# Residual channel mixing, Scharr edge filter, two convolutions, group and batch norm

A Trainium2 kernel in Tile, and a series of changes to it. Each change is traced through the code, then its result is given.

The main loop walks `step` and four quarters `q`. In each quarter it runs `Layer3`, `Layer2` and `Front` for every image whose index `i = step - at - NS * b` is in range, then `Gram`, then `tick()`, which advances every generator in `chains` by one segment. `Gram` accumulates a channel product in PSUM, and `gram_chain` turns it into the mixing matrix and coefficients left in `lead[b]`. `Front` mixes, normalizes, filters and stores to `x2_d`; `Layer2` reloads that, convolves and keeps `x3`; `Layer3` convolves again, stores `y_d` and collects the sums for the final batch-norm loop. `InOrder` keeps the wrapped engines' instructions in program order, and waits between engines and DMAs follow from the order in which the code accesses each tile.

## The inputs

The reference program's inputs, by name, type and shape:

~~~text
x: float32 [16, 64, 128, 128]
L0_conv_conv_w: float32 [64, 64]
L2_conv_W: float32 [64, 64, 3, 3]
L2_conv_b: float32 [64]
L3_conv_w_bin: float32 [64, 64, 3, 3]
L3_conv_w1x1: float32 [64, 64, 1, 1]
L3_conv_b1x1: float32 [64]
L3_conv_gamma: float32 [64]
L3_conv_beta: float32 [64]
~~~

## The kernel

This version passes the check below.

~~~python
from contextlib import ExitStack
import numpy as np
import concourse.bass as bass
import concourse.tile as tile
from concourse import mybir
from concourse._compat import with_exitstack
F32 = mybir.dt.float32
AF = mybir.ActivationFunctionType
ALU = mybir.AluOpType
AX = mybir.AxisListType
B, C, H, W = 16, 64, 128, 128
P = 128
HW = H * W
HH = H // 2
NP = H // 2
R = 8
NS = HH // R
EARLY = 3
CP = 4
GN_EPS = 1e-5
BN_EPS = 1e-5
TO_SLOTS = [(0, 0, 1, 0), (0, 1, 0, 0), (0, 1, 1, 1), (1, 0, 0, 1), (1, 0, 1, 2), (1, 1, 0, 2)]
TO_PAIRS = [(0, 0, 0, 1), (0, 0, 1, 0), (0, 1, 0, 0), (1, 0, 1, 2), (1, 1, 0, 2), (1, 1, 1, 1)]
PLANE = NP * W
def single(table, n):
    for o in range(2):
        planes = [i for m, i, half, _ in table if (m, half) == (n, o)]
        if len(planes) == 1:
            return o, planes[0]
NAMES = [("I", P), ("same", P), ("hsame", P), ("gavg", P), ("gmean", P), ("bnavg", P), ("Id", C), ("q", 1),
         ("keep0", 1), ("keep1", 1), ("lower", 1), ("upper", 1)]
AT = {}
K_END = 0
for _n, _w in NAMES:
    AT[_n] = (K_END, K_END + _w)
    K_END += _w
class InOrder:
    def __init__(self, tc, engine):
        self.tc, self.engine = tc, engine
    def __getattr__(self, name):
        call = getattr(self.engine, name)
        def ordered(*args, **kwargs):
            return self.tc.keep_in_program_order(call(*args, **kwargs))
        return ordered
def constants():
    k = np.zeros((P, K_END), np.float32)
    p = np.arange(P)
    ch = p % C
    def put(name, a):
        k[:, AT[name][0]:AT[name][1]] = a
    same = ch[:, None] == ch[None, :]
    pair = ch[:, None] // 2 == ch[None, :] // 2
    put("I", np.eye(P))
    put("same", same)
    put("hsame", 0.5 * same)
    put("gavg", 0.25 * pair)
    put("gmean", pair / (2.0 * HW))
    put("bnavg", (ch[:, None] == (p // 2)[None, :]) / (B * HW))
    put("Id", ch[:, None] == np.arange(C)[None, :])
    put("q", 0.25)
    put("keep0", (~((ch >= C // 4) & (ch < C // 2)))[:, None])
    put("keep1", (~(ch < C // 4))[:, None])
    put("lower", (p < C)[:, None])
    put("upper", (p >= C)[:, None])
    return k
@with_exitstack
def tile_kernel(ctx: ExitStack, tc: tile.TileContext, x, cw_h, w2_t, b2, wbin_t, w1_t, b1, gamma, beta, consts, out):
    nc = tc.nc
    pe, dve, act, sp, pool = (InOrder(tc, e) for e in (nc.tensor, nc.vector, nc.scalar, nc.sync, nc.gpsimd))
    PSUM = bass.MemoryType.PSUM
    cpool = ctx.enter_context(tc.tile_pool(name="cpool", bufs=1))
    dram = ctx.enter_context(tc.tile_pool(name="dram", bufs=1, space=bass.MemoryType.DRAM))
    small = ctx.enter_context(tc.tile_pool(name="small", bufs=4))
    kc = cpool.tile([P, K_END], F32, name="kc")
    nc.sync.dma_start(kc, consts)
    def k(name):
        return kc[:, AT[name][0]:AT[name][1]]
    def load_const(src, shape, name):
        t = cpool.tile(shape, F32, name=name)
        nc.sync.dma_start(t, src)
        return t
    cwh = load_const(cw_h, [P, C], "cwh")
    b2_sb = load_const(b2, [P, 1], "b2_sb")
    b1_sb = load_const(b1, [P, 1], "b1_sb")
    gamma_sb = load_const(gamma, [P, 1], "gamma_sb")
    beta_sb = load_const(beta, [P, 1], "beta_sb")
    bn_sum = cpool.tile([P, B * NS], F32, name="bn_sum")
    bn_sq = cpool.tile([P, B * NS], F32, name="bn_sq")
    x2_d = [dram.tile([W + 2 * C * PLANE + W], F32, name=f"x2_d{b}") for b in range(B)]
    x3_d = [dram.tile([C * HW], F32, name=f"x3_d{b}") for b in range(B)]
    y_d = [dram.tile([C * HW], F32, name=f"y_d{b}") for b in range(B)]
    def flat(ap):
        return ap.rearrange("p j w -> p (j w)")
    def halves(d, h, r0, n):
        v = d[0:C * HW].rearrange("(c r) -> c r", r=HW)
        return v[:, (h * HH + r0) * W:(h * HH + r0 + n) * W]
    def pairs(d, s):
        return d.rearrange("(c j s w) -> c j s w", j=NP, s=2, w=W)[:, :, s, :]
    def planes(d, shift=0):
        return d[W + shift:W + shift + 2 * C * PLANE].rearrange("(p j w) -> p j w", j=NP, w=W)
    with ExitStack() as ph:
        wpool = ph.enter_context(tc.tile_pool(name="wpool", bufs=1))
        xin = ph.enter_context(tc.tile_pool(name="xin", bufs=2))
        work = ph.enter_context(tc.tile_pool(name="work", bufs=2))
        ring = ph.enter_context(tc.tile_pool(name="ring", bufs=2))
        stp = ph.enter_context(tc.tile_pool(name="stp", bufs=2))
        ps_two = ph.enter_context(tc.tile_pool(name="ps_two", bufs=2, space=PSUM))
        ps_one = ph.enter_context(tc.tile_pool(name="ps_one", bufs=1, space=PSUM))
        ps_po = ph.enter_context(tc.tile_pool(name="ps_po", bufs=1, space=PSUM))
        ps_g = ph.enter_context(tc.tile_pool(name="ps_g", bufs=1, space=PSUM))
        ps_sm = ph.enter_context(tc.tile_pool(name="ps_sm", bufs=1, space=PSUM))
        def sv(name, n=1):
            return small.tile([P, n], F32, tag=name, name=name)
        def cols(o):
            return slice(o * C, (o + 1) * C)
        last = [1]
        def small_product(dst, wt, src):
            for o in (1 - last[0], last[0]):
                pe.matmul(dst[cols(o)], wt[:, cols(o)], src, start=True, stop=True)
            last[0] = o
        bank = ps_sm.tile([P, 512], F32, name="bank")
        turn = [0]
        def sm(n, rows=P):
            if n > 8:
                return bank[0:rows, P:P + n]
            turn[0] = (turn[0] + 1) % 16
            return bank[0:rows, 8 * turn[0]:8 * turn[0] + n]
        xw = wpool.tile([P, W // 2, C + 1, 2], F32, name="xw")
        nc.gpsimd.memset(xw[:, :, C, :], 1.0)
        xh = wpool.tile([P, 3, R + 2, W + 2], F32, name="xh")
        nc.gpsimd.memset(xh, 0.0)
        junk = wpool.tile([P, R * W], mybir.dt.bfloat16, name="junk")
        wbd = wpool.tile([P, P], F32, name="wbd")
        nc.gpsimd.memset(wbd, 0.0)
        w2 = wpool.tile([P, 3, 3, P], F32, name="w2")
        w3 = wpool.tile([P, 3, 3, P], F32, name="w3")
        nc.gpsimd.memset(w2, 0.0)
        nc.gpsimd.memset(w3, 0.0)
        for slot, i, o, ky in TO_SLOTS:
            nc.scalar.dma_start(w2[i * C:(i + 1) * C, slot, :, o * C:(o + 1) * C], w2_t[:, ky])
        w0 = wpool.tile([P, P], F32, name="w0")
        nc.gpsimd.memset(w0, 0.0)
        wb = work.tile([P, R + 1, W + 2], F32, tag="u", name="wb")
        wb = flat(wb)[0:C, 0:9 * C].rearrange("p (y x c) -> p y x c", y=3, x=3)
        w1 = work.tile([P, R, W + 2], F32, tag="e", name="w1", bufs=1)[0:C, 0, 0:C]
        nc.scalar.dma_start(wb, wbin_t)
        nc.scalar.dma_start(w1, w1_t)
        for ky in range(3):
            pw = sm(3 * C, rows=C).rearrange("p (k c) -> p k c", k=3)
            for kx in range(3):
                nc.tensor.matmul(pw[:, kx, :], wb[:, ky, kx, :], w1, start=True, stop=True)
            for slot, i, o, kk in TO_PAIRS:
                if kk == ky:
                    nc.vector.tensor_copy(w3[i * C:(i + 1) * C, slot, :, o * C:(o + 1) * C], pw)
        packed = {}
        for name, w, table in (("pk2", w2, TO_SLOTS), ("pk3", w3, TO_PAIRS)):
            nc.vector.tensor_add(w[:, 2], w[:, 0], w[:, 1])
            packed[name] = wpool.tile([P, 2, C], F32, name=name)
            for n in range(2):
                o, i = single(table, n)
                for kx, half in ((1, i), (0, 1 - i)):
                    nc.vector.tensor_copy(
                        packed[name][half * C:(half + 1) * C, n], w[i * C:(i + 1) * C, n, kx, o * C:(o + 1) * C]
                    )
        diffs, twins = {}, {}
        for name in ("d2", "d3"):
            diffs[name] = wpool.tile([P, 2, CP, W + 2], F32, name=name)
            nc.gpsimd.memset(diffs[name], 0.0)
            twins[name] = wpool.tile([P, 2, CP, W + 2], F32, name=f"q{name}")
            nc.gpsimd.memset(twins[name], 0.0)
        chains = []
        def tick():
            for c in list(chains):
                if next(c, chains) is chains:
                    chains.remove(c)
        def rstd(mE, eps):
            me = sv("me", 2)
            dve.tensor_copy(me, mE)
            nv = sv("nv")
            dve.scalar_tensor_tensor(nv, me[:, 0:1], me[:, 0:1], me[:, 1:2], op0=ALU.mult, op1=ALU.subtract)
            var = sv("var")
            dve.tensor_scalar(var, nv, -1.0, eps, op0=ALU.mult, op1=ALU.add)
            sd = sv("sd")
            act.activation(sd, var, AF.Sqrt)
            yield
            r0 = sv("r0")
            dve.reciprocal(r0, sd)
            e = sv("e")
            dve.scalar_tensor_tensor(e, var, r0, r0, op0=ALU.mult, op1=ALU.mult)
            dve.tensor_scalar(e, e, -0.5, 1.5, op0=ALU.mult, op1=ALU.add)
            r = sv("r")
            dve.tensor_mul(r, r0, e)
            return r, me[:, 0:1]
        def coefficients(st, put):
            s2 = sv("s2", 2)
            dve.tensor_reduce(s2, st, axis=AX.X, op=ALU.add)
            yield
            pm = sm(2)
            small_product(pm, k("gmean"), s2)
            yield
            r, mean = yield from rstd(pm, GN_EPS)
            co = sv("co", 2)
            dve.tensor_copy(co[:, 0:1], r)
            dve.scalar_tensor_tensor(co[:, 1:2], mean, -1.0, r, op0=ALU.mult, op1=ALU.mult)
            put(co)
        lead = {}
        def gram_chain(b, pg):
            gs = stp.tile([P, C + 1], F32, tag="gs", name=f"gs_{b}", bufs=1)
            dve.tensor_copy(gs, pg)
            if b > 1:
                yield
            gd = sm(C + 1)
            small_product(gd, k("same"), gs)
            yield
            g = stp.tile([P, C + 1], F32, tag="g", name=f"g_{b}", bufs=1)
            dve.tensor_scalar_mul(g, gd, 1.0 / HW)
            mu = g[:, C:C + 1]
            st = sv("st0", 2)
            dve.tensor_copy(st[:, 0:1], mu)
            junk0 = stp.tile([P, C], F32, tag="junk0", name=f"junk0_{b}", bufs=1)
            dve.scalar_tensor_tensor(
                junk0, g[:, 0:C], 1.0, k("Id"), op0=ALU.mult, op1=ALU.mult, accum_out=st[:, 1:2]
            )
            if b > 1:
                yield
            pm = sm(2)
            small_product(pm, k("gavg"), st)
            yield
            r, mean = yield from rstd(pm, GN_EPS)
            vv = sv("vv", 5)
            dve.tensor_scalar_mul(vv[:, 0:1], mu, -1.0)
            dve.tensor_sub(vv[:, 1:2], mu, mean)
            dve.tensor_copy(vv[:, 2:3], mu)
            dve.tensor_sub(vv[:, 3:4], mu, mean)
            dve.tensor_scalar_mul(vv[:, 4:5], mean, -1.0)
            if b > 1:
                yield
            pr = sm(2 * P, rows=2)
            pe.matmul(pr[:, 0:P], vv[:, 0:2], k("hsame"), start=True, stop=True)
            pe.matmul(pr[:, P:2 * P], vv[:, 2:4], k("hsame"), start=True, stop=True)
            yield
            rw = stp.tile([2, 2 * P], F32, tag="rw", name=f"rw_{b}", bufs=1)
            dve.tensor_copy(rw, pr)
            if b > 1:
                yield
            pc = sm(C)
            pe.matmul(pc, rw[:, 0:P], rw[:, P:P + C], start=True, stop=True)
            yield
            cs = stp.tile([P, 2, C], F32, tag="cs", name=f"cs_{b}", bufs=1)
            for s in range(2):
                dve.tensor_add(cs[:, s, :], pc, g[:, 0:C])
            rc = stp.tile([P, C], F32, tag="rc", name=f"rc_{b}", bufs=1)
            dve.tensor_scalar(rc, cwh, r, 0.5, op0=ALU.mult, op1=ALU.mult)
            csf = cs.rearrange("p s c -> p (s c)")
            if b > 1:
                yield
            pq = sm(C)
            small_product(pq, csf, rc)
            yield
            r2 = sv("r2")
            dve.tensor_mul(r2, r, r)
            for s in range(2):
                rows = slice(s * C, (s + 1) * C)
                dve.tensor_scalar_mul(wbd[rows, rows], pq[rows], r2[rows])
            ad = stp.tile([P, C], F32, tag="ad", name=f"ad_{b}", bufs=1)
            dve.scalar_tensor_tensor(ad, pq, r2, k("Id"), op0=ALU.mult, op1=ALU.add)
            abd = stp.tile([P, P], F32, tag="abd", name=f"abd_{b}", bufs=EARLY + 3)
            dve.tensor_add(abd, wbd, k("I"))
            if b > 1:
                yield
            pd = sm(C + 3)
            small_product(pd[:, 0:C], csf, ad)
            small_product(pd[:, C:C + 2], abd, vv[:, 2:4])
            small_product(pd[:, C + 2:C + 3], wbd, vv[:, 4:5])
            yield
            pp = stp.tile([P, 2, C], F32, tag="pp", name=f"pp_{b}", bufs=1)
            for s in range(2):
                dve.tensor_mul(pp[:, s, :], pd[:, 0:C], ad)
            av = sv("av", 3)
            dve.tensor_copy(av, pd[:, C:C + 3])
            if b > 1:
                yield
            pk = sm(1)
            small_product(pk, pp.rearrange("p s c -> p (s c)"), k("q"))
            yield
            bias = sv("bias")
            dve.tensor_copy(bias, av[:, 2:3])
            st1 = sv("st1", 2)
            dve.tensor_add(st1[:, 0:1], av[:, 0:1], bias)
            t = sv("t1")
            dve.scalar_tensor_tensor(t, av[:, 1:2], av[:, 1:2], pk, op0=ALU.mult, op1=ALU.subtract)
            dve.scalar_tensor_tensor(
                st1[:, 1:2], st1[:, 0:1], st1[:, 0:1], t, op0=ALU.mult, op1=ALU.subtract
            )
            if b > 1:
                yield
            pm = sm(2)
            small_product(pm, k("gavg"), st1)
            yield
            r, mean = yield from rstd(pm, GN_EPS)
            co = stp.tile([P, 4], F32, tag="co1", name=f"co1_{b}", bufs=EARLY + 3)
            dve.tensor_copy(co[:, 0:1], r)
            dve.tensor_sub(co[:, 1:2], bias, mean)
            dve.tensor_mul(co[:, 1:2], co[:, 1:2], r)
            dve.reciprocal(co[:, 2:3], r)
            dve.tensor_copy(co[:, 3:4], mean)
            lead[b] = abd, co
        class Gram:
            first, last = 0, NS + 1
            def __init__(self, b):
                self.b, self.xr, self.w = b, {}, 0
            def at(self, i, q):
                b = self.b
                CG = C // 8
                if i < NS:
                    if q == 0 and i != 1:
                        for m in range(i + (1 if i == 2 else 2) if i else 0, min(i + 3, NS)):
                            t = xin.tile([P, CG, W], F32, tag="xr", name=f"xr_{b}_{m}", bufs=3)
                            sp.dma_start(t, x[b].rearrange("c h w -> h c w")[:, m * CG:(m + 1) * CG, :])
                            self.xr[m] = t
                    if q == 3 and i > 0:
                        for m in (0, 1) if i == 1 else (i,):
                            act.copy(
                                xw[:, :, m * CG:(m + 1) * CG, :].rearrange("p w c t -> p c w t"),
                                self.xr.pop(m).rearrange("p c (w t) -> p c w t", t=2),
                            )
                    return
                n = 4 * (i - NS) + q
                if n == 0:
                    self.pg = ps_g.tile([P, CP, W], F32, tag="g", name=f"pg_{b}")[:, 0, 0:C + 1]
                for _ in range(22 if n < 4 else 20 if n < 6 else 0):
                    w = self.w
                    s = w % 2
                    pe.matmul(
                        self.pg[s * C:(s + 1) * C, :], xw[:, w // 2, 0:C, s], xw[:, w // 2, :, s],
                        start=(w < 2), stop=(w >= W - 2),
                    )
                    last[0] = s
                    self.w += 1
                if n == 6:
                    chains.append(gram_chain(b, self.pg))
        lo, hi = slice(0, C), slice(C, P)
        coefs2, coefs3 = {}, {}
        class Front:
            first, last = -3, NS
            def __init__(self, b):
                self.b, self.xs, self.po, self.x2 = b, {}, {}, {}
                self.st = stp.tile([P, 2, NS], F32, tag="st2", name=f"st2_{b}")
            def chunk(self, i):
                return xh[:, (self.b * NS + i) % 3]
            def normalized(self, dst, src, rows=slice(0, P)):
                act.activation(dst, src, AF.Identity, bias=self.co[rows, 1:2], scale=self.co[rows, 0:1])
            def load(self, i):
                b = self.b
                t = xin.tile([P, R, W], F32, tag="x", name=f"x_{b}_{i}")
                for h in range(2):
                    sp.dma_start(flat(t[h * C:(h + 1) * C]), halves(x[b].rearrange("c h w -> (c h w)"), h, i * R, R))
                self.xs[i] = t
            def mix(self, i, g):
                po = ps_po.tile([P, CP, W], F32, tag="po", name=f"po_{self.b}_{i}_{g}")
                small_product(po, self.abd, self.xs[i][:, g * CP:(g + 1) * CP, :])
                self.po[i, g] = po
            def prepare(self, i, g):
                po = self.po[i, g]
                self.normalized(self.chunk(i)[:, 1 + g * CP:1 + (g + 1) * CP, 1:1 + W], po)
                if g == 0 and i > 0:
                    self.normalized(self.chunk(i - 1)[:, R + 1, 1:1 + W], po[:, 0, :])
                if g == 1 and i + 1 < NS:
                    self.normalized(self.chunk(i + 1)[:, 0, 1:1 + W], po[:, CP - 1, :])
            def at(self, i, q):
                b = self.b
                if q == 0:
                    if i == -3:
                        self.xe = xin.tile([P, W], F32, tag="xe", name=f"xe_{b}", bufs=1)
                        sp.dma_start(self.xe[lo], x[b][:, HH, :])
                        sp.dma_start(self.xe[hi], x[b][:, HH - 1, :])
                        sp.dma_start(x2_d[b][0:W].rearrange("(p w) -> p w", p=1), w0[0:1, 0:W])
                    if i + 3 < NS:
                        self.load(i + 3)
                    if -1 <= i < NS - 1:
                        self.prepare(i + 1, 1)
                    if 1 <= i:
                        self.store(i - 1)
                        act.activation(
                            junk.rearrange("p (j w) -> p j w", w=W), self.x2.pop(i - 1), AF.Square,
                            accum_out=self.st[:, 1, i - 1:i],
                        )
                    if i == NS:
                        chains.append(coefficients(self.st, lambda co: coefs2.update({b: co})))
                if q == 1 and -2 <= i < NS - 2:
                    if i == -2:
                        self.abd, self.co = lead.pop(b)
                        self.pe = ps_g.tile([P, CP, W], F32, tag="g", name=f"pe_{b}")[:, 0, :]
                        small_product(self.pe, self.abd, self.xe)
                    self.mix(i + 2, 0)
                if q == 2:
                    if i == -2:
                        nc.gpsimd.memset(self.chunk(0)[lo, 0, :], 0.0)
                        self.normalized(self.chunk(0)[hi, 0, 1:1 + W], self.pe[hi], hi)
                        self.pel = small.tile([P, W], F32, tag="pel", name=f"pel_{b}", bufs=1)
                        self.normalized(self.pel[lo], self.pe[lo], lo)
                    if i == NS - 2:
                        nc.gpsimd.memset(self.chunk(NS - 1)[hi, R + 1, :], 0.0)
                        act.copy(self.chunk(NS - 1)[lo, R + 1, 1:1 + W], self.pel[lo])
                if 0 <= i < NS:
                    self.sobel(i, q)
                if q == 2 and -2 <= i < NS - 2:
                    self.prepare(i + 2, 0)
                if q == 3 and -2 <= i < NS - 2:
                    self.mix(i + 2, 1)
                    self.xs.pop(i + 2)
            def sobel(self, i, q):
                b = self.b
                v = self.chunk(i)
                if q == 0:
                    self.u = work.tile([P, R + 1, W + 2], F32, tag="u", name=f"u_{b}_{i}")
                    self.e = work.tile([P, R, W + 2], F32, tag="e", name=f"e_{b}_{i}", bufs=1)
                    dve.scalar_tensor_tensor(
                        self.u, v[:, 1:R + 2, :], 3.0, v[:, 0:R + 1, :], op0=ALU.mult, op1=ALU.add
                    )
                    dve.tensor_sub(self.e, v[:, 2:R + 2, :], v[:, 0:R, :])
                h, p = self.u[:, 0:R, :], self.e[:, :, 0:W + 1]
                gx, gy = h[:, :, 0:W], p[:, :, 0:W]
                if q == 1:
                    dve.scalar_tensor_tensor(h, h, 3.0, self.u[:, 1:R + 1, :], op0=ALU.mult, op1=ALU.add)
                    dve.scalar_tensor_tensor(p, self.e[:, :, 1:W + 2], 3.0, p, op0=ALU.mult, op1=ALU.add)
                    dve.tensor_sub(gx, h[:, :, 2:W + 2], gx)
                if q == 2:
                    act.activation(gx, gx, AF.Abs)
                    dve.scalar_tensor_tensor(gy, gy, 3.0, p[:, :, 1:W + 1], op0=ALU.mult, op1=ALU.add)
                if q == 3:
                    act.activation(gy, gy, AF.Abs)
                    x2 = gx
                    dve.scalar_tensor_tensor(
                        x2, v[:, 1:1 + R, 1:1 + W], self.co[:, 2:3], gx, op0=ALU.mult, op1=ALU.add
                    )
                    dve.scalar_tensor_tensor(
                        x2, gy, self.co[:, 3:4], x2, op0=ALU.add, op1=ALU.add, accum_out=self.st[:, 0, i:i + 1]
                    )
                    self.x2[i] = x2
            def store(self, i):
                d = planes(x2_d[self.b]).rearrange("(c s) j w -> c s j w", s=2)
                for h in range(2):
                    for s in range(2):
                        j0 = (h * HH + i * R) // 2
                        sp.dma_start(
                            d[:, s, j0:j0 + R // 2, :],
                            self.x2[i][h * C:(h + 1) * C].rearrange("p (j s) w -> p s j w", s=2)[:, s],
                        )
        def by_parity(t):
            v = t[:, 0:R, :].rearrange("p (j s) w -> p s j w", s=2)
            return v[:, 0], v[:, 1]
        def difference(d, t, n=R):
            even, odd = by_parity(t)
            after = t[:, 1:R + 1, :].rearrange("p (j s) w -> p s j w", s=2)[:, 1]
            m = n // 2
            dve.tensor_sub(d[:, 0, 0:m, 1:1 + W], even[:, 0:m], odd[:, 0:m])
            dve.tensor_sub(d[:, 1, 0:m, 1:1 + W], after[:, 0:m], odd[:, 0:m])
        def taps(o, p, wts, srcs, pad=0):
            made = []
            for kx in (1, 0, 2):
                o0, o1 = (0, W) if kx == 1 else (1, W) if kx == 0 else (0, W - 1)
                for wt, src in zip(wts, srcs):
                    made.append((
                        p[cols(o), :, o0:o1], wt[:, kx, cols(o)], src[:, :, o0 + kx - 1 + pad:o1 + kx - 1 + pad]
                    ))
            return made
        def issue(halves):
            n = [0, 0]
            while n[0] < len(halves[0]) or n[1] < len(halves[1]):
                o = 1 - last[0]
                if n[o] == len(halves[o]):
                    o = last[0]
                dst, wt, src = halves[o][n[o]]
                n[o] += 1
                pe.matmul(dst, wt, src, start=(n[o] == 1), stop=(n[o] == len(halves[o])))
                last[0] = o
        def products(p, wts, srcs):
            issue([taps(o, p, wts, srcs) for o in range(2)])
        def shared(p, wt, t, m=CP):
            products(p[:, 0:m], [wt[:, 2]], [by_parity(t)[1][:, 0:m]])
        def own(p, n, table, wt, name, m=CP):
            d, q, pk = diffs[name][:, n, 0:m], twins[name][:, n, 0:m], packed[f"pk{name[1]}"][:, n]
            o, _ = single(table, n)
            some = [None, None]
            some[1 - o] = taps(1 - o, p[:, 0:m], [wt[:, n]], [d], 1)
            some[o] = [
                (p[cols(o), 0:m], pk, q[:, :, 1:1 + W]),
                (p[cols(o), 0:m, 0:W - 1], wt[:, n, 2, cols(o)], d[:, :, 2:1 + W]),
            ]
            issue(some)
        tiles3 = {}
        class Layer2:
            first, last = -2, NS
            def __init__(self, b):
                self.b, self.v, self.res, self.p = b, {}, {}, {}
                self.st = stp.tile([P, 2, NS], F32, tag="st3", name=f"st3_{b}")
                tiles3[b] = []
            def load(self, i):
                b = self.b
                t = ring.tile([P, R + 1, W], F32, tag="v2", name=f"v2_{b}_{i}", bufs=3)
                parts = [(i * R, 0, R + 1)] if i + 1 < NS else [(i * R, 0, R), (0, R, 1)]
                for c0, c1, shift in ((0, C // 4, 1), (C // 4, C // 2, -1), (C // 2, C, 0)):
                    src = planes(x2_d[b], shift).rearrange("(c s) j w -> s c j w", s=2)
                    for j, at, n in parts:
                        for s in range(2):
                            sp.dma_start(flat(t[s * C + c0:s * C + c1, at:at + n]), flat(src[s, c0:c1, j:j + n, :]))
                self.v[i] = t
            def load_residual(self, i):
                b = self.b
                t = ring.tile([P, R, W], F32, tag="xr2", name=f"xr2_{b}_{i}")
                src = planes(x2_d[b]).rearrange("(c s) j w -> c s j w", s=2)
                sp.dma_start(flat(t[hi]), flat(src[:, 1, i * R:(i + 1) * R, :]))
                parts = [(i * R + 1, 0, R)] if i + 1 < NS else [(i * R + 1, 0, R - 1), (0, R - 1, 1)]
                for j, at, n in parts:
                    sp.dma_start(flat(t[lo, at:at + n]), flat(src[:, 0, j:j + n, :]))
                self.res[i] = t
            def store(self, i):
                d, t = x3_d[self.b], tiles3[self.b][i]
                for s in range(2):
                    v = pairs(d, 1)[:, i * R:(i + 1) * R, :].rearrange("c (n s) w -> c s n w", s=2)
                    sp.dma_start(v[:, s], t[hi, s])
                for s in range(2):
                    j = i * R + 1 + s
                    m = CP if i + 1 < NS or s == 0 else CP - 1
                    if j + 2 * m <= NP:
                        v = pairs(d, 0)[:, j:j + 2 * m, :].rearrange("c (n s) w -> c s n w", s=2)[:, 0]
                    else:
                        v = pairs(d, 0)[:, j - 1:j - 1 + 2 * m, :].rearrange("c (n s) w -> c s n w", s=2)[:, 1]
                    sp.dma_start(v, t[lo, s, 0:m])
                if i + 1 == NS:
                    sp.dma_start(pairs(d, 0)[:, 0:1, :], t[lo, 1, CP - 1:CP])
            def twin(self):
                d, q = diffs["d2"], twins["d2"]
                for n in range(2):
                    _, i = single(TO_SLOTS, n)
                    pool.dma_start(flat(q[cols(i), n]), flat(d[cols(i), n]))
                    pool.dma_start(
                        flat(q[cols(1 - i), n])[:, 1:CP * (W + 2)], flat(d[cols(i), n])[:, 0:CP * (W + 2) - 1]
                    )
            def at(self, i, q):
                b = self.b
                closing = i + 1 == NS
                m = CP - 1 if closing else CP
                if q == 0:
                    if 1 <= i:
                        x3 = tiles3[b][i - 1]
                        two = self.p.pop(i - 1)[0]
                        dve.scalar_tensor_tensor(
                            x3.rearrange("p s j w -> p (s j w)"), two.rearrange("p s j w -> p (s j w)"), 1.0,
                            x3.rearrange("p s j w -> p (s j w)"), op0=ALU.mult, op1=ALU.add,
                            accum_out=self.st[:, 0, i - 1:i],
                        )
                    if 0 <= i < NS:
                        difference(diffs["d2"], self.v[i], R if i + 1 < NS else R - 2)
                        self.twin()
                if q == 1:
                    if i + 2 < NS:
                        self.load(i + 2)
                    if -1 <= i < NS - 1:
                        self.load_residual(i + 1)
                    if 1 <= i:
                        act.activation(
                            junk, tiles3[b][i - 1].rearrange("p s j w -> p (s j w)"), AF.Square,
                            accum_out=self.st[:, 1, i - 1:i],
                        )
                    if i == NS:
                        chains.append(coefficients(self.st, lambda co: coefs3.update({b: co})))
                if q == 2:
                    if -1 <= i < NS - 1:
                        if i == -1:
                            self.co = coefs2.pop(b)
                        t = self.v[i + 1]
                        act.activation(t, t, AF.Identity, bias=self.co[:, 1:2], scale=self.co[:, 0:1])
                        act.mul(t[:, :, 0:1], t[:, :, 0:1], k("keep0"))
                        act.mul(t[:, :, W - 1:W], t[:, :, W - 1:W], k("keep1"))
                    if 0 <= i < NS:
                        t = self.v[i]
                        one = ps_one.tile([P, CP, W], F32, tag="one", name=f"one2_{b}_{i}")
                        two = ps_two.tile([P, 2, CP, W], F32, tag="two", name=f"two2_{b}_{i}")
                        self.p[i] = two, one
                        shared(one, w2, t, m)
                        if closing:
                            small_product(one[:, m, :], w0, t[:, R, :])
                        own(two[:, 1], 1, TO_SLOTS, w2, "d2", m)
                        if closing:
                            p = two[:, 1, m:CP]
                            issue([taps(0, p, [w2[:, 1]], [t[:, R:R + 1, :]]), taps(1, p, [w2[:, 0]], [t[:, R - 1:R, :]])])
                    if 1 <= i:
                        self.store(i - 1)
                if q == 3:
                    if 0 <= i < NS:
                        t = self.v.pop(i)
                        two, one = self.p[i]
                        own(two[:, 0], 0, TO_SLOTS, w2, "d2", m)
                        if closing:
                            products(
                                two[:, 0, m:CP], [w2[:, 0], w2[:, 1]], [t[:, R - 2:R - 1, :], t[:, R - 1:R, :]]
                            )
                        x3 = ring.tile([P, 2, CP, W], F32, tag="x3", name=f"x3_{b}_{i}", bufs=NS + 2)
                        tiles3[b].append(x3)
                        for s, res in enumerate(by_parity(self.res.pop(i))):
                            dve.scalar_tensor_tensor(x3[:, s], one, b2_sb, res, op0=ALU.add, op1=ALU.add)
        class Layer3:
            first, last = -1, NS
            def __init__(self, b):
                self.b, self.v, self.p, self.y = b, {}, {}, {}
            def prepare(self, i):
                b, tiles = self.b, tiles3[self.b]
                t = ring.tile([P, R + 1, W], F32, tag="v3", name=f"v3_{b}_{i}")
                self.v[i] = t
                def norm(dst, src, co):
                    act.activation(dst, src, AF.Identity, bias=co[:, 1:2], scale=co[:, 0:1])
                if i == 0:
                    self.co = coefs3.pop(b)
                    self.edge = {}
                    for half in ("lower", "upper"):
                        self.edge[half] = sv(f"edge_{half}", 2)
                        dve.tensor_scalar_mul(self.edge[half], self.co, k(half))
                    norm(t[:, 0, :], tiles[NS - 1][:, 1, CP - 1, :], self.edge["lower"])
                else:
                    norm(t[:, 0, :], tiles[i - 1][:, 1, CP - 1, :], self.co)
                v = t[:, 1:R + 1, :].rearrange("p (n s) w -> p s n w", s=2)
                norm(v[:, 0], tiles[i][:, 0], self.co)
                m = CP if i + 1 < NS else CP - 1
                norm(v[:, 1, 0:m], tiles[i][:, 1, 0:m], self.co)
                if m < CP:
                    norm(t[:, R, :], tiles[i][:, 1, m, :], self.edge["upper"])
            def twin(self):
                d, q = diffs["d3"], twins["d3"]
                for n in range(2):
                    _, i = single(TO_PAIRS, n)
                    act.copy(q[cols(i), n, :, 1:1 + W], d[cols(i), n, :, 1:1 + W])
                    act.copy(q[cols(1 - i), n, :, 2:2 + W], d[cols(i), n, :, 1:1 + W])
            def at(self, i, q):
                b = self.b
                n = b * NS + i
                if q == 0 and 0 <= i < NS:
                    t = self.v[i]
                    one = ps_one.tile([P, CP, W], F32, tag="one", name=f"one3_{b}_{i}")
                    two = ps_two.tile([P, 2, CP, W], F32, tag="two", name=f"two3_{b}_{i}")
                    self.p[i] = two, one
                    shared(one, w3, t)
                    own(two[:, 0], 0, TO_PAIRS, w3, "d3")
                if q == 1:
                    if 0 <= i < NS:
                        two, one = self.p[i]
                        own(two[:, 1], 1, TO_PAIRS, w3, "d3")
                        self.v.pop(i)
                        self.c = ring.tile([P, CP * W], F32, tag="c3", name=f"c3_{b}_{i}", bufs=1)
                        act.activation(self.c, flat(one), AF.Identity, bias=b1_sb)
                    if i + 1 < NS:
                        self.prepare(i + 1)
                    if 1 <= i:
                        y = self.y.pop(i - 1)
                        for s in range(2):
                            for z in range(2):
                                v = pairs(y_d[b], s)[:, (i - 1) * R:i * R, :].rearrange("c (n z) w -> c z n w", z=2)
                                sp.dma_start(v[:, z], y[s * C:(s + 1) * C, z])
                if q == 2:
                    if 0 <= i < NS:
                        y = ring.tile([P, 2, CP, W], F32, tag="y", name=f"y_{b}_{i}")
                        self.y[i] = y
                        two = self.p.pop(i)[0].rearrange("p s j w -> p s (j w)")
                        dve.scalar_tensor_tensor(
                            y.rearrange("p s j w -> p s (j w)"), two, 1.0,
                            self.c.unsqueeze(1).to_broadcast([P, 2, CP * W]),
                            op0=ALU.mult, op1=ALU.add, accum_out=bn_sum[:, n:n + 1],
                        )
                    if i + 1 < NS:
                        difference(diffs["d3"], self.v[i + 1])
                if q == 3:
                    if i + 1 < NS:
                        self.twin()
                    if 0 <= i < NS:
                        act.activation(
                            junk, self.y[i].rearrange("p s j w -> p (s j w)"), AF.Square,
                            accum_out=bn_sq[:, n:n + 1],
                        )
        starts = ((Layer3, 35), (Layer2, 25), (Front, 15))
        live = {}
        def run(stage, b, i, q):
            if 0 <= b < B and stage.first <= i <= stage.last:
                if (stage, b) not in live:
                    live[stage, b] = stage(b)
                live[stage, b].at(i, q)
        pace = {}
        at = 0
        for b in range(B):
            half = 1 <= b <= 2 * EARLY
            pace[b] = at, 2 if half else 1
            at += (NS // 2 if half else NS) + {0: 4, 2 * EARLY: 2}.get(b, 0)
        for step in range(8 * (B - 1) + 35 + NS + 1):
            for q in range(4):
                for stage, at in starts:
                    for b in range(B):
                        run(stage, b, step - at - NS * b, q)
                for b in range(B):
                    at, n = pace[b]
                    for m in range(n):
                        v = 4 * n * (step - at) + n * q + m
                        run(Gram, b, v // 4, v % 4)
                tick()
        while chains:
            tick()
    ps_sm = ctx.enter_context(tc.tile_pool(name="ps_bn", bufs=1, space=PSUM))
    mv = cpool.tile([P, 2], F32, name="mv")
    dve.tensor_reduce(mv[:, 0:1], bn_sum, axis=AX.X, op=ALU.add)
    dve.tensor_reduce(mv[:, 1:2], bn_sq, axis=AX.X, op=ALU.add)
    pm = ps_sm.tile([P, 2], F32, name="pm_bn")
    pe.matmul(pm, k("bnavg"), mv, start=True, stop=True)
    me = cpool.tile([P, 2], F32, name="me_bn")
    dve.tensor_copy(me, pm)
    var = cpool.tile([P, 1], F32, name="var_bn")
    dve.scalar_tensor_tensor(var, me[:, 0:1], me[:, 0:1], me[:, 1:2], op0=ALU.mult, op1=ALU.subtract)
    dve.tensor_scalar(var, var, -1.0, BN_EPS, op0=ALU.mult, op1=ALU.add)
    sd = cpool.tile([P, 1], F32, name="sd_bn")
    act.activation(sd, var, AF.Sqrt)
    r0 = cpool.tile([P, 1], F32, name="r0_bn")
    dve.reciprocal(r0, sd)
    e = cpool.tile([P, 1], F32, name="e_bn")
    dve.scalar_tensor_tensor(e, var, r0, r0, op0=ALU.mult, op1=ALU.mult)
    dve.tensor_scalar(e, e, -0.5, 1.5, op0=ALU.mult, op1=ALU.add)
    sc = cpool.tile([P, 1], F32, name="sc")
    dve.tensor_mul(sc, r0, e)
    dve.tensor_mul(sc, sc, gamma_sb)
    sh = cpool.tile([P, 1], F32, name="sh")
    dve.tensor_mul(sh, me[:, 0:1], sc)
    dve.tensor_sub(sh, beta_sb, sh)
    io = ctx.enter_context(tc.tile_pool(name="io", bufs=6))
    N = 16 * W
    NQ = HH * W // N
    parts = [(b, q) for b in range(B) for q in range(NQ)]
    loaded = {}
    def whole(d, q):
        return d.rearrange("(p n) -> p n", p=P)[:, q * N:(q + 1) * N]
    def fetch(n):
        if n < len(parts):
            b, q = parts[n]
            yt = io.tile([P, N], F32, tag="yt", name=f"yt_{b}_{q}")
            sp.dma_start(yt, whole(y_d[b], q))
            rt = io.tile([P, N], F32, tag="rt", name=f"rt_{b}_{q}")
            sp.dma_start(rt, whole(x3_d[b], q))
            loaded[n] = yt, rt
    for n in range(4):
        fetch(n)
    for n, (b, q) in enumerate(parts):
        fetch(n + 4)
        yt, rt = loaded.pop(n)
        act.activation(yt, yt, AF.Relu, bias=sh, scale=sc)
        dve.scalar_tensor_tensor(rt, yt, 255.0, rt, op0=ALU.min, op1=ALU.add)
        sp.dma_start(whole(out[b].rearrange("c h w -> (c h w)"), q), rt)
def kernel(x, L0_conv_conv_w, L2_conv_W, L2_conv_b, L3_conv_w_bin, L3_conv_w1x1, L3_conv_b1x1, L3_conv_gamma,
           L3_conv_beta):
    import concourse.bacc as bacc
    from concourse.bass_utils import run_bass_kernel_spmd
    def laid(a):
        return np.ascontiguousarray(a)
    def both(a):
        return laid(np.tile(np.asarray(a).reshape(C, -1), (2, 1)))
    def twice(a):
        return laid(np.repeat(np.asarray(a).reshape(C, -1), 2, axis=0))
    given = {
        "x": laid(x),
        "cw_h": both(np.asarray(L0_conv_conv_w).T),
        "w2_t": laid(np.asarray(L2_conv_W).transpose(1, 2, 3, 0)),
        "b2": both(L2_conv_b),
        "wbin_t": laid(np.asarray(L3_conv_w_bin).transpose(0, 2, 3, 1)),
        "w1_t": laid(np.asarray(L3_conv_w1x1).reshape(C, C).T),
        "b1": both(L3_conv_b1x1),
        "gamma": twice(L3_conv_gamma),
        "beta": twice(L3_conv_beta),
        "consts": constants(),
    }
    nc = bacc.Bacc("TRN2", target_bir_lowering=False, num_devices=1)
    args = {
        n: nc.dram_tensor(f"in_{n}", a.shape, mybir.dt.from_np(a.dtype), kind="ExternalInput").ap()
        for n, a in given.items()
    }
    out = nc.dram_tensor("out_0", (B, C, H, W), F32, kind="ExternalOutput").ap()
    with tile.TileContext(nc) as tc:
        tile_kernel(tc, **args, out=out)
    res = run_bass_kernel_spmd(nc, [{f"in_{n}": a for n, a in given.items()}], core_ids=[0])
    return res.results[0]["out_0"]
~~~

## The check

Each version is built for the chip and then run in the instruction-level simulator with its race detector on. The run must end, and the outputs must be finite and agree with the reference within bounds. A version can fail by a data race (a PSUM bank conflict among them), a semaphore race, a deadlock, NaN or inf, wrong values, a read of memory that it has not written, or a refusal by the build. The simulator fills memory that was never written with NaN and refuses most reads of bytes that still belong to an earlier tile. Tile gives a tile its slot at its first write; tiles of one tag take their slots in the order in which the code first writes them, while other ready work may be reordered; a deadlock over slots is found when the kernel is built.

## Change 1, to the kernel above

~~~diff
--- before.py
+++ after.py
@@ -543,6 +543,8 @@
                 closing = i + 1 == NS
                 m = CP - 1 if closing else CP
                 if q == 0:
+                    if i + 2 < NS:
+                        self.load(i + 2)
                     if 1 <= i:
                         x3 = tiles3[b][i - 1]
                         two = self.p.pop(i - 1)[0]
~~~

The change adds a call of `self.load(i + 2)` at `q == 0` of `Layer2.at` and keeps the call at `q == 1`, so each chunk is loaded into two `v2` tiles. Two things are to be checked: whether the three slots of `v2` suffice for the order in which the tiles are now first written, and whether every element of `x2_d` that the earlier call reads has been stored by then.

`v2` has `bufs=3`. At index `i` the tile of chunk `i` is read until `q == 2` or later, chunk `i + 1` holds a second slot, and the first tile of chunk `i + 2` takes the third. `self.v[i] = t` is then overwritten by the second call, so that first tile has only its load DMAs as accessors. Its slot is free when they end, and the second tile takes it. No circle over slots forms.

`starts` lists `(Layer2, 25)` ahead of `(Front, 15)`. At step 23, `q == 0`, `Layer2` of image 0 has `i = -2` and calls `load(0)`. Only after that does `Front`, with `i = 8`, call `self.store(i - 1)`, which writes chunk 7: plane rows 28 to 31 and 60 to 63.

`load(0)` takes rows 0 to 8, but under `(C // 4, C // 2, -1)` column 0 of row 0 is one element earlier: the last element of row 63 of the preceding plane. The load comes first in program order, so the store waits for it, never the reverse. It fetches unwritten memory, which holds NaN.

Verdict: it produces NaN or inf.

Result: the version produced NaN or inf.

~~~text
NonfiniteError: x2_d0_77 has 16 nan elements, 0.08680555555555555%
~~~

## Change 2, to the kernel above

~~~diff
--- before.py
+++ after.py
@@ -425,19 +425,19 @@
                     dve.scalar_tensor_tensor(h, h, 3.0, self.u[:, 1:R + 1, :], op0=ALU.mult, op1=ALU.add)
                     dve.scalar_tensor_tensor(p, self.e[:, :, 1:W + 2], 3.0, p, op0=ALU.mult, op1=ALU.add)
                     dve.tensor_sub(gx, h[:, :, 2:W + 2], gx)
+                    dve.scalar_tensor_tensor(gy, gy, 3.0, p[:, :, 1:W + 1], op0=ALU.mult, op1=ALU.add)
+                if q == "before 2":
+                    act.activation(gx, gx, AF.Abs)
+                    act.activation(gy, gy, AF.Abs)
                 if q == 2:
-                    act.activation(gx, gx, AF.Abs)
-                    dve.scalar_tensor_tensor(gy, gy, 3.0, p[:, :, 1:W + 1], op0=ALU.mult, op1=ALU.add)
+                    dve.scalar_tensor_tensor(
+                        gx, v[:, 1:1 + R, 1:1 + W], self.co[:, 2:3], gx, op0=ALU.mult, op1=ALU.add
+                    )
                 if q == 3:
-                    act.activation(gy, gy, AF.Abs)
-                    x2 = gx
                     dve.scalar_tensor_tensor(
-                        x2, v[:, 1:1 + R, 1:1 + W], self.co[:, 2:3], gx, op0=ALU.mult, op1=ALU.add
+                        gx, gy, self.co[:, 3:4], gx, op0=ALU.add, op1=ALU.add, accum_out=self.st[:, 0, i:i + 1]
                     )
-                    dve.scalar_tensor_tensor(
-                        x2, gy, self.co[:, 3:4], x2, op0=ALU.add, op1=ALU.add, accum_out=self.st[:, 0, i:i + 1]
-                    )
-                    self.x2[i] = x2
+                    self.x2[i] = gx
             def store(self, i):
                 d = planes(x2_d[self.b]).rearrange("(c s) j w -> c s j w", s=2)
                 for h in range(2):
@@ -450,12 +450,10 @@
         def by_parity(t):
             v = t[:, 0:R, :].rearrange("p (j s) w -> p s j w", s=2)
             return v[:, 0], v[:, 1]
-        def difference(d, t, n=R):
+        def difference(name, n, t, m=CP):
             even, odd = by_parity(t)
             after = t[:, 1:R + 1, :].rearrange("p (j s) w -> p s j w", s=2)[:, 1]
-            m = n // 2
-            dve.tensor_sub(d[:, 0, 0:m, 1:1 + W], even[:, 0:m], odd[:, 0:m])
-            dve.tensor_sub(d[:, 1, 0:m, 1:1 + W], after[:, 0:m], odd[:, 0:m])
+            dve.tensor_sub(diffs[name][:, n, 0:m, 1:1 + W], (after if n else even)[:, 0:m], odd[:, 0:m])
         def taps(o, p, wts, srcs, pad=0):
             made = []
             for kx in (1, 0, 2):
@@ -530,14 +528,13 @@
                     sp.dma_start(v, t[lo, s, 0:m])
                 if i + 1 == NS:
                     sp.dma_start(pairs(d, 0)[:, 0:1, :], t[lo, 1, CP - 1:CP])
-            def twin(self):
+            def twin(self, n):
                 d, q = diffs["d2"], twins["d2"]
-                for n in range(2):
-                    _, i = single(TO_SLOTS, n)
-                    pool.dma_start(flat(q[cols(i), n]), flat(d[cols(i), n]))
-                    pool.dma_start(
-                        flat(q[cols(1 - i), n])[:, 1:CP * (W + 2)], flat(d[cols(i), n])[:, 0:CP * (W + 2) - 1]
-                    )
+                _, i = single(TO_SLOTS, n)
+                pool.dma_start(flat(q[cols(i), n]), flat(d[cols(i), n]))
+                pool.dma_start(
+                    flat(q[cols(1 - i), n])[:, 1:CP * (W + 2)], flat(d[cols(i), n])[:, 0:CP * (W + 2) - 1]
+                )
             def at(self, i, q):
                 b = self.b
                 closing = i + 1 == NS
@@ -552,8 +549,8 @@
                             accum_out=self.st[:, 0, i - 1:i],
                         )
                     if 0 <= i < NS:
-                        difference(diffs["d2"], self.v[i], R if i + 1 < NS else R - 2)
-                        self.twin()
+                        difference("d2", 0, self.v[i], m)
+                        self.twin(0)
                 if q == 1:
                     if i + 2 < NS:
                         self.load(i + 2)
@@ -601,6 +598,9 @@
                         tiles3[b].append(x3)
                         for s, res in enumerate(by_parity(self.res.pop(i))):
                             dve.scalar_tensor_tensor(x3[:, s], one, b2_sb, res, op0=ALU.add, op1=ALU.add)
+                    if -1 <= i < NS - 1:
+                        difference("d2", 1, self.v[i + 1], CP if i + 2 < NS else CP - 1)
+                        self.twin(1)
         class Layer3:
             first, last = -1, NS
             def __init__(self, b):
@@ -626,16 +626,16 @@
                 norm(v[:, 1, 0:m], tiles[i][:, 1, 0:m], self.co)
                 if m < CP:
                     norm(t[:, R, :], tiles[i][:, 1, m, :], self.edge["upper"])
-            def twin(self):
+            def twin(self, n):
                 d, q = diffs["d3"], twins["d3"]
-                for n in range(2):
-                    _, i = single(TO_PAIRS, n)
-                    act.copy(q[cols(i), n, :, 1:1 + W], d[cols(i), n, :, 1:1 + W])
-                    act.copy(q[cols(1 - i), n, :, 2:2 + W], d[cols(i), n, :, 1:1 + W])
+                _, i = single(TO_PAIRS, n)
+                act.copy(q[cols(i), n, :, 1:1 + W], d[cols(i), n, :, 1:1 + W])
+                act.copy(q[cols(1 - i), n, :, 2:2 + W], d[cols(i), n, :, 1:1 + W])
             def at(self, i, q):
                 b = self.b
                 n = b * NS + i
                 if q == 0 and 0 <= i < NS:
+                    self.twin(1)
                     t = self.v[i]
                     one = ps_one.tile([P, CP, W], F32, tag="one", name=f"one3_{b}_{i}")
                     two = ps_two.tile([P, 2, CP, W], F32, tag="two", name=f"two3_{b}_{i}")
@@ -668,10 +668,11 @@
                             op0=ALU.mult, op1=ALU.add, accum_out=bn_sum[:, n:n + 1],
                         )
                     if i + 1 < NS:
-                        difference(diffs["d3"], self.v[i + 1])
+                        difference("d3", 0, self.v[i + 1])
                 if q == 3:
                     if i + 1 < NS:
-                        self.twin()
+                        self.twin(0)
+                        difference("d3", 1, self.v[i + 1])
                     if 0 <= i < NS:
                         act.activation(
                             junk, self.y[i].rearrange("p s j w -> p (s j w)"), AF.Square,
@@ -692,6 +693,11 @@
             at += (NS // 2 if half else NS) + {0: 4, 2 * EARLY: 2}.get(b, 0)
         for step in range(8 * (B - 1) + 35 + NS + 1):
             for q in range(4):
+                if q == 2:
+                    for b in range(B):
+                        i = step - starts[2][1] - NS * b
+                        if 0 <= i < NS:
+                            live[Front, b].sobel(i, "before 2")
                 for stage, at in starts:
                     for b in range(B):
                         run(stage, b, step - at - NS * b, q)
~~~

The change moves parts of `sobel` to earlier quarters, with a new `"before 2"` part, and splits `difference` and `twin` by `n` over different quarters. Two things are to be checked: whether each half of `diffs` and `twins` is rewritten only after `own` has read it for the previous chunk, and whether `gx` and `gy` get their steps in order before `self.x2[i]` is stored.

In `Layer2`, half 0 is written at `q == 0` of `i` and read by `own(two[:, 0], 0, TO_SLOTS, w2, "d2", m)` at `q == 3`; the next write is at `q == 0` of `i + 1`. Half 1 of chunk `i + 1` is written at `q == 3` of `i`, one quarter after chunk `i` was read and chunk `i + 1` normalized at `q == 2`. The next image's `i = -1` falls on this image's `i = 7`, in the same quarters.

In `Layer3`, `own` reads half 0 at `q == 0` and half 1 at `q == 1`. `diffs` half 0 is rewritten at `q == 2`, `twins` half 0 and `diffs` half 1 at `q == 3`, and `twins` half 1 at the head of the next `q == 0`. Every rewrite follows its read.

In `sobel`, `gx` and `gy` are complete at the end of `q == 1`. `"before 2"` opens quarter 2 and takes both absolute values. `q == 2` adds the scaled `v`, and `q == 3` adds `gy` and sets `self.x2[i] = gx`. Meanwhile `prepare` writes chunks `i + 1` and `i + 2`, other slots modulo 3. `store` runs at the next `q == 0`.

Verdict: it passes the check.

Result: the version passed the check.

## Change 3, to the kernel above

~~~diff
--- before.py
+++ after.py
@@ -592,11 +592,10 @@
                     if 0 <= i < NS:
                         t = self.v.pop(i)
                         two, one = self.p[i]
-                        own(two[:, 0], 0, TO_SLOTS, w2, "d2", m)
+                        own(two[:, 1], 1, TO_SLOTS, w2, "d2", m)
                         if closing:
-                            products(
-                                two[:, 0, m:CP], [w2[:, 0], w2[:, 1]], [t[:, R - 2:R - 1, :], t[:, R - 1:R, :]]
-                            )
+                            p = two[:, 1, m:CP]
+                            issue([taps(0, p, [w2[:, 1]], [t[:, R:R + 1, :]]), taps(1, p, [w2[:, 0]], [t[:, R - 1:R, :]])])
                         x3 = ring.tile([P, 2, CP, W], F32, tag="x3", name=f"x3_{b}_{i}", bufs=NS + 2)
                         tiles3[b].append(x3)
                         for s, res in enumerate(by_parity(self.res.pop(i))):
@@ -677,7 +676,7 @@
                             junk, self.y[i].rearrange("p s j w -> p (s j w)"), AF.Square,
                             accum_out=bn_sq[:, n:n + 1],
                         )
-        starts = ((Layer3, 35), (Layer2, 25), (Front, 15))
+        starts = ((Layer3, 36), (Layer2, 26), (Front, 15))
         live = {}
         def run(stage, b, i, q):
             if 0 <= b < B and stage.first <= i <= stage.last:
@@ -689,8 +688,8 @@
         for b in range(B):
             half = 1 <= b <= 2 * EARLY
             pace[b] = at, 2 if half else 1
-            at += (NS // 2 if half else NS) + {0: 4, 2 * EARLY: 2}.get(b, 0)
-        for step in range(8 * (B - 1) + 35 + NS + 1):
+            at += NS // 2 if half else NS if b else NS + 2
+        for step in range(8 * (B - 1) + 36 + NS + 1):
             for q in range(4):
                 for stage, at in starts:
                     for b in range(B):
~~~

The change alters the products that `Layer2` issues at `q == 3`, starts `Layer2` and `Layer3` one step later, and shortens the gaps in `pace`. Two things are to be checked: whether the new pace keeps `pg` and `pe` from needing the one `ps_g` slot at once, and whether both halves of `two` are written with their own products before the addition into `x3`.

`ps_g` has one slot for tag `"g"`. `pg` is first written at v = 32 and last read by `dve.tensor_copy(gs, pg)` in the quarter of v = 38. `pace` now starts images 0 to 7 at steps 0, 10, 14, 18, 22, 26, 30 and 34. So `pg` lives in steps 8 to 9, then in step 14, 18, 22, 26, 30 or 34, then in 42 to 43 and every eighth step after. `pe` lives in `q == 1` and `q == 2` of steps 13, 21, 29, 37, 45 and so on. The two never meet.

`two` is `[P, 2, CP, W]`, two banks. `q == 2` fills `two[:, 1]`, `q == 3` now fills `two[:, 1]` a second time, and `shared` goes to `one`. The bank of `two[:, 0]` receives no product.

At step 27, `i = 1`, `q == 0`, the addition into `x3` reads `two.rearrange("p s j w -> p (s j w)")` of chunk 0, all 1024 columns. This is the first tile of tag `"two"`, so its first 512 columns were never written, and the read is refused.

Verdict: it reads memory that it has not written, or goes out of bounds.

Result: the version read memory that it had not written, or went out of bounds.

~~~text
RuntimeError: Attempt to read data for psum tensor two2_0_0_1757 (id: 37) accessed memory that's partially uninitialized
~~~

## Change 4, on top of change 2

~~~diff
--- before.py
+++ after.py
@@ -207,10 +207,8 @@
         def gram_chain(b, pg):
             gs = stp.tile([P, C + 1], F32, tag="gs", name=f"gs_{b}", bufs=1)
             dve.tensor_copy(gs, pg)
-            if b > 1:
-                yield
             gd = sm(C + 1)
-            small_product(gd, k("same"), gs)
+            pe.matmul(gd, k("same"), gs, start=True, stop=True)
             yield
             g = stp.tile([P, C + 1], F32, tag="g", name=f"g_{b}", bufs=1)
             dve.tensor_scalar_mul(g, gd, 1.0 / HW)
@@ -221,10 +219,8 @@
             dve.scalar_tensor_tensor(
                 junk0, g[:, 0:C], 1.0, k("Id"), op0=ALU.mult, op1=ALU.mult, accum_out=st[:, 1:2]
             )
-            if b > 1:
-                yield
             pm = sm(2)
-            small_product(pm, k("gavg"), st)
+            pe.matmul(pm, k("gavg"), st, start=True, stop=True)
             yield
             r, mean = yield from rstd(pm, GN_EPS)
             vv = sv("vv", 5)
@@ -233,16 +229,13 @@
             dve.tensor_copy(vv[:, 2:3], mu)
             dve.tensor_sub(vv[:, 3:4], mu, mean)
             dve.tensor_scalar_mul(vv[:, 4:5], mean, -1.0)
-            if b > 1:
-                yield
             pr = sm(2 * P, rows=2)
             pe.matmul(pr[:, 0:P], vv[:, 0:2], k("hsame"), start=True, stop=True)
             pe.matmul(pr[:, P:2 * P], vv[:, 2:4], k("hsame"), start=True, stop=True)
             yield
             rw = stp.tile([2, 2 * P], F32, tag="rw", name=f"rw_{b}", bufs=1)
             dve.tensor_copy(rw, pr)
-            if b > 1:
-                yield
+            yield
             pc = sm(C)
             pe.matmul(pc, rw[:, 0:P], rw[:, P:P + C], start=True, stop=True)
             yield
~~~

The change replaces `small_product` with one full matmul for `gd` and the first `pm` in `gram_chain`, drops three conditional yields and makes the one after `rw` unconditional. Two things are to be checked: whether `gd`, `pr` and `pc`, which share columns of `bank`, are each read before the next is written, and whether `lead[b]` is set before `Front` pops it for every `b`.

`gd`, `pr` and `pc` have 65, 256 and 64 columns, so `sm` starts each at column 128 of `bank`. `dve.tensor_scalar_mul(g, gd, 1.0 / HW)` opens the segment after `gd`, and `pr` is written two segments later. `dve.tensor_copy(rw, pr)` opens the segment after `pr`, and the yield that is now unconditional stands between it and `pc`. `cs` reads `pc` before `pq`. The one-piece `gd` matmul spans all quadrants of the bank, but the Trainium skill's page "PSUM — Partial Sum Buffer" states that a group's first matmul clears bits, not data, so products in the rotating columns survive.

Chains start at quarters (4 * step + q) 38, 67, 83 and every 16 up to 147, then 190 and every 32. There are now 11 yields for `b <= 1` and 15 otherwise, so a chain ends before the next begins. `lead[b]` is set at 49, 78, 98, 162 and 205 for images 0, 1, 2, 6 and 7. `Front` pops it at 53 + 32b: 53, 85, 117, 245 and 277.

Verdict: it passes the check.

Result: the version passed the check.

## Change 5, to the kernel above

~~~diff
--- before.py
+++ after.py
@@ -233,16 +233,13 @@
             dve.tensor_copy(vv[:, 2:3], mu)
             dve.tensor_sub(vv[:, 3:4], mu, mean)
             dve.tensor_scalar_mul(vv[:, 4:5], mean, -1.0)
-            if b > 1:
-                yield
             pr = sm(2 * P, rows=2)
             pe.matmul(pr[:, 0:P], vv[:, 0:2], k("hsame"), start=True, stop=True)
             pe.matmul(pr[:, P:2 * P], vv[:, 2:4], k("hsame"), start=True, stop=True)
             yield
             rw = stp.tile([2, 2 * P], F32, tag="rw", name=f"rw_{b}", bufs=1)
             dve.tensor_copy(rw, pr)
-            if b > 1:
-                yield
+            yield
             pc = sm(C)
             pe.matmul(pc, rw[:, 0:P], rw[:, P:P + C], start=True, stop=True)
             yield
@@ -252,10 +249,8 @@
             rc = stp.tile([P, C], F32, tag="rc", name=f"rc_{b}", bufs=1)
             dve.tensor_scalar(rc, cwh, r, 0.5, op0=ALU.mult, op1=ALU.mult)
             csf = cs.rearrange("p s c -> p (s c)")
-            if b > 1:
-                yield
             pq = sm(C)
-            small_product(pq, csf, rc)
+            pe.matmul(pq, csf, rc, start=True, stop=True)
             yield
             r2 = sv("r2")
             dve.tensor_mul(r2, r, r)
~~~

The change drops the conditional yields before `pr` and `pq` in `gram_chain`, makes the one after `rw` unconditional, and computes `pq` with one full matmul. Two things are to be checked: whether `pc` is read from its columns of `bank` before `pq` is written there, and whether `lead[b]` is set before `Front` pops it for every `b`.

`pc` and `pq` both have 64 columns, and `sm` places each at column 128 of `bank`. After the yield behind `pc`, the segment runs `dve.tensor_add(cs[:, s, :], pc, g[:, 0:C])` for both `s`, then `rc`, then `pe.matmul(pq, csf, rc, start=True, stop=True)`. The matmul's weights are `cs` itself, so it waits for the two additions that read `pc`. A yield is not needed for that order. The single matmul uses all 128 columns of `csf`, the same two halves `small_product` issued.

A chain starts at v = 38: quarter (4 * step + q) 38 for image 0, 67 for image 1, 83 to 147 in steps of 16 for images 2 to 6, 190 and every 32 from image 7. The yields are now 11 for `b <= 1` and 16 otherwise. `lead[b]` is thus set at 49, 78, 99, 163 and 206 for images 0, 1, 2, 6 and 7, and `lead.pop(b)` comes at 53 + 32b: 53, 85, 117, 245 and 277. A last segment can share its quarter with the next chain's `gs` copy, which touches no column of `bank`.

Verdict: it passes the check.

Result: the version passed the check.
